# A change to a kernel

A Trainium2 kernel in Tile for eight cores. Each change is traced through the code before it is run; then its result is given, and at the end why.

## The inputs

From the reference program:

~~~python
kernel_name = 'mk_prb_d1_jaxref_r8_79b53e'
~~~

The reference program's inputs, by name, type and shape, before any split over the cores:

~~~text
L0_attn_x: bfloat16 [8, 256, 128]
L0_attn_norm_g: bfloat16 [128]
L0_attn_norm_b: bfloat16 [128]
L0_attn_Wq: bfloat16 [128, 1024]
L0_attn_Wkv: bfloat16 [128, 2048]
L0_attn_q_scale: bfloat16 [64]
L0_attn_k_scale: bfloat16 [64]
L0_attn_null_kv: bfloat16 [16, 4, 64]
L0_attn_Wout: bfloat16 [1024, 128]
L0_ffn_sg_w: bfloat16 [256, 128]
L0_ffn_su_w: bfloat16 [256, 128]
L0_ffn_sd_w: bfloat16 [128, 256]
L0_ffn_router_w: bfloat16 [8, 128]
L0_ffn_routing_bias: bfloat16 [8]
L0_ffn_wg: bfloat16 [8, 256, 128]
L0_ffn_wu: bfloat16 [8, 256, 128]
L0_ffn_wd: bfloat16 [8, 128, 256]
~~~

## The kernel

This version passes the check below.

~~~python
import math
import concourse.tile as tile
from concourse import bass, mybir
from concourse.kernels.custom_comms.mesh import tile_mesh_allgather_device
F32 = mybir.dt.float32
BF16 = mybir.dt.bfloat16
U16 = mybir.dt.uint16
ALU = mybir.AluOpType
ACT = mybir.ActivationFunctionType
AX = mybir.AxisListType
H, DH = 16, 64
EPS = 1e-5
def input_shard_spec():
    return {"L0_attn_x": (("core_a", "core_b", "hbm"), None, None)}
def _slopes():
    start = 2.0 ** (-(2.0 ** (-(math.log2(H) - 3))))
    return [start * start**i for i in range(H)]
ET = mybir.EngineType
ORDERED = {ET.PE, ET.Activation, ET.DVE, ET.Pool, ET.SP}
CEN = (64.0, 165.0)
def kernel(tc, ins, outs):
    nc = tc.nc
    out = outs[0]
    x = ins["L0_attn_x"]
    sl = _slopes()
    dram_w = nc.dram_tensor("w_rows", [16, 128], BF16)
    with (
        tc.sbuf_pool(name="const", bufs=1) as cp,
        tc.sbuf_pool(name="work", bufs=1) as wp,
        tc.sbuf_pool(name="rot", bufs=3) as rp,
        tc.psum_pool(name="ps", bufs=8) as ps,
        nc.allow_low_precision("bf16 operands for the tensor engine"),
        tc.manual_schedule(engines=ORDERED),
    ):
        def P(shape=(128, 512), dt=F32):
            return ps.tile(list(shape), dt, name="p", tag="p")
        x_sb = wp.tile([128, 2, 128], BF16, name="x_sb")
        nc.sync.dma_start(out=x_sb[:], in_=x[0].rearrange("(t p) d -> p t d", p=128))
        nc.scalar.preload_act_table_set("natural_log_exp_and_others")
        rw = wp.tile([8, 128], BF16, name="rw")
        nc.scalar.dma_start(out=rw[:], in_=ins["L0_ffn_router_w"][:, :])
        gb = wp.tile([128, 2], BF16, name="gb")
        nc.scalar.dma_start(out=gb[:, 0:1], in_=ins["L0_attn_norm_g"][:].unsqueeze(1))
        nc.scalar.dma_start(out=gb[:, 1:2], in_=ins["L0_attn_norm_b"][:].unsqueeze(1))
        wq = wp.tile([128, 1024], BF16, name="wq")
        wk = wp.tile([128, 1024], BF16, name="wk")
        wv = wp.tile([128, 1024], BF16, name="wv")
        nc.sync.dma_start(out=wq[:], in_=ins["L0_attn_Wq"][:, :])
        nc.sync.dma_start(out=wk[:], in_=ins["L0_attn_Wkv"][:, 0:1024])
        nc.sync.dma_start(out=wv[:], in_=ins["L0_attn_Wkv"][:, 1024:2048])
        qks = wp.tile([64, 2], BF16, name="qks")
        wgT = wp.tile([128, 1, 2304], BF16, name="wgT")
        wuT = wp.tile([128, 1, 2304], BF16, name="wuT")
        wdT = wp.tile([128, 2, 1152], BF16, name="wdT")
        wo = wp.tile([128, 8, 128], BF16, name="wo")
        for dst, wname, sname in ((wgT, "L0_ffn_wg", "L0_ffn_sg_w"), (wuT, "L0_ffn_wu", "L0_ffn_su_w")):
            nc.sync.dma_start_transpose(dst[:, :, 0:256], ins[sname][:, :])
            nc.sync.dma_start_transpose(dst[:, :, 256:2304], ins[wname].rearrange("e i h -> (e i) h"))
        zz = cp.tile([128, 512], BF16, name="zz")
        nc.vector.memset(zz[:], 0.0)
        idb = cp.tile([128, 128], BF16, name="idb")
        nc.gpsimd.affine_select(
            out=idb[:], in_=zz[:, 0:128], compare_op=ALU.not_equal, fill=1.0, base=0,
            pattern=[[-1, 128]], channel_multiplier=1,
        )
        def warm(n):
            pz = P()
            for _ in range(n):
                nc.tensor.matmul(pz[:], zz[:, 0:128], zz[:], start=True, stop=True)
        warm(4)
        one = cp.tile([128, 128], BF16, name="one")
        nc.vector.memset(one[:], 1.0)
        ones = cp.tile([128, 4, 32], BF16, name="ones")
        nc.vector.memset(ones[:], 0.0)
        for jj in range(4):
            for a in range(2):
                nc.vector.memset(ones[a * 64 : (a + 1) * 64, jj, 2 * jj + a : 2 * jj + a + 1], 1.0)
        ind = cp.tile([128, 4, 8], BF16, name="ind")
        nc.gpsimd.affine_select(out=ind[:], in_=zz[:, 0:32].rearrange("p (b r) -> p b r", b=4),
                                compare_op=ALU.not_equal, fill=2.0**8, base=0,
                                pattern=[[-32, 4], [-1, 8]], channel_multiplier=1)
        sel = cp.tile([128, 4, 8, 64], BF16, name="sel")
        nc.vector.tensor_copy(sel[:], ind[:].unsqueeze(3).to_broadcast([128, 4, 8, 64]))
        slo = cp.tile([128, 16], F32, name="slo")
        hid = cp.tile([128, 16], F32, name="hid")
        nc.gpsimd.iota(hid[:], pattern=[[1, 16]], base=1, channel_multiplier=0, allow_small_or_imprecise_dtypes=True)
        nc.scalar.activation(slo[:], hid[:], ACT.Exp, scale=math.log(sl[0]))
        pos = cp.tile([128, 4], F32, name="pos")
        for v, off in enumerate((-CEN[0], -CEN[1], 128.0 - CEN[1])):
            nc.gpsimd.iota(pos[:, v : v + 1], pattern=[[0, 1]], base=int(off), channel_multiplier=1,
                           allow_small_or_imprecise_dtypes=True)
        nc.vector.memset(pos[:, 3:4], CEN[0] - CEN[1])
        io = cp.tile([128, 8], F32, name="io")
        nc.gpsimd.iota(io[:], pattern=[[1, 8]], base=0, channel_multiplier=0, allow_small_or_imprecise_dtypes=True)
        pi = wp.tile([128, 2, 4], F32, name="pi")
        for g in range(4):
            nc.gpsimd.iota(pi[32 * g : 32 * (g + 1)], pattern=[[4 * int(CEN[0] - CEN[1]), 2], [-8, 4]],
                           base=-8 - 4 * int(CEN[0]), channel_multiplier=1, allow_small_or_imprecise_dtypes=True)
        rb = wp.tile([128, 8], BF16, name="rb")
        nc.gpsimd.dma_start(out=rb[:], in_=ins["L0_ffn_routing_bias"][:].partition_broadcast(128))
        nul = wp.tile([128, 128], BF16, name="nul")
        nc.gpsimd.memset(nul[:], 0.0)
        nc.gpsimd.dma_start(
            out=nul[0:128:4, :], in_=ins["L0_attn_null_kv"][:, :, :].rearrange("h (n c) d -> (h n) (c d)", n=2)
        )
        for n, nm in enumerate(("L0_attn_q_scale", "L0_attn_k_scale")):
            nc.gpsimd.dma_start(out=qks[:, n : n + 1], in_=ins[nm][:].unsqueeze(1))
        ns = wp.tile([128, 64], F32, name="ns")
        nn = wp.tile([128, 2], F32, name="nn")
        nk = wp.tile([128, 2, 64], BF16, name="nk")
        nkm = cp.tile([128, 2, 32], BF16, name="nkm")
        nkb = wp.tile([128, 4, 2, 32], BF16, name="nkb")
        pm = wp.tile([128, 2, 4], F32, name="pm")
        pq = wp.tile([128, 4], F32, name="pq")
        nva = wp.tile([128, 2, 4, 65], BF16, name="nva")
        pn = wp.tile([128, 256], BF16, name="pn")
        def null_masks_a():
            nc.gpsimd.memset(nkm[:], 1.0)
            for a in range(2):
                q = nkm[a * 64 : (a + 1) * 64]
                for base, s0 in ((-8 * a, 1), (8 * a + 7, -1)):
                    nc.gpsimd.affine_select(out=q, in_=q, compare_op=ALU.is_ge, fill=0.0, base=base,
                                            pattern=[[-16 * s0, 2], [s0, 32]], channel_multiplier=0)
        def null_masks_b():
            for g in range(4):
                b = slice(32 * g, 32 * (g + 1))
                nc.vector.tensor_tensor(pm[b], pi[b],
                                        slo[b, 4 * g : 4 * g + 4].unsqueeze(1).to_broadcast([32, 2, 4]), op=ALU.mult)
            nc.vector.tensor_scalar(pq[:], pi[:, 0, :], -8.0 - 4.0 * CEN[0], None, op0=ALU.is_equal)
            nc.vector.scalar_tensor_tensor(out=pq[:], in0=pi[:, 0, :], scalar=-4.0 - 4.0 * CEN[0], in1=pq[:],
                                           op0=ALU.is_equal, op1=ALU.add)
            nc.scalar.activation(pm[:], pm[:], ACT.Exp, scale=0.25)
        def null_keys_a():
            nc.vector.reduce_sum(nn[:, 0:1], ns[:], axis=AX.X)
            nc.vector.tensor_scalar(nn[:, 0:1], nn[:, 0:1], 1e-24, 2.0**16, op0=ALU.max, op1=ALU.mult)
        def null_keys_b():
            for a in range(2):
                nc.vector.tensor_scalar(nk[:, a, :], nul[:, 0:64], nn[:, 1:2], 2.0**8, op0=ALU.mult, op1=ALU.mult)
            pnk = P((128, 4, 32), BF16)
            nc.tensor.transpose(pnk[:].rearrange("p g c -> p (g c)"), nk[:].rearrange("p a d -> p (a d)"), idb[:])
            nc.vector.tensor_tensor(nkb[:], nkm[:].unsqueeze(1).to_broadcast([128, 4, 2, 32]),
                                    pnk[:].unsqueeze(2).to_broadcast([128, 4, 2, 32]), op=ALU.mult)
        def null_values():
            nc.gpsimd.tensor_tensor(pm[:], pm[:], pq[:].unsqueeze(1).to_broadcast([128, 2, 4]), op=ALU.mult)
            nc.gpsimd.tensor_copy(nva[:, :, :, 64:65], pm[:].unsqueeze(3))
            nc.gpsimd.tensor_tensor(nva[:, :, :, 0:64],
                                    nul[:, 64:128].unsqueeze(1).unsqueeze(1).to_broadcast([128, 2, 4, 64]),
                                    pm[:].unsqueeze(3).to_broadcast([128, 2, 4, 64]), op=ALU.mult)
        pxr = P((128, 2, 256), BF16)
        nc.tensor.transpose(pxr[:, 1, 0:8], rw[:], idb[0:8, 0:8])
        for t in range(2):
            nc.tensor.transpose(pxr[:, 0, t * 128 : (t + 1) * 128], x_sb[:, t, :], idb[:])
        xr = wp.tile([128, 2, 256], BF16, name="xr")
        nc.scalar.copy(xr[:, 0, :], pxr[:, 0, :])
        nc.scalar.copy(xr[:, 1, 0:8], pxr[:, 1, 0:8])
        pl = P((128, 3, 8))
        nc.tensor.matmul(pl[:, 2, :], one[:], xr[:, 1, 0:8], start=True, stop=True)
        for t in range(2):
            nc.tensor.matmul(pl[:, t, :], xr[:, 0, t * 128 : (t + 1) * 128], xr[:, 1, 0:8], start=False, stop=True,
                             skip_group_check=True)
        st = wp.tile([128, 2, 6], F32, name="st")
        mv = wp.tile([128, 2, 2], F32, name="mv")
        for t in range(2):
            nc.vector.bn_stats(st[:, t, :], x_sb[:, t, :])
        for t in range(2):
            nc.vector.bn_aggr(mv[:, t, :], st[:, t, :])
        vv = wp.tile([128, 2, 2], F32, name="vv")
        nc.vector.tensor_scalar(vv[:, 0, :], mv[:, :, 1], 1.0 + EPS, EPS * EPS, op0=ALU.mult, op1=ALU.add)
        nc.vector.tensor_scalar(vv[:, 1, :], mv[:, :, 1], EPS, None, op0=ALU.add)
        nc.scalar.activation(vv[:], vv[:], ACT.Ln)
        arg = cp.tile([128, 4, 16], F32, name="arg")
        nc.vector.tensor_tensor(arg[:], pos[:].unsqueeze(2).to_broadcast([128, 4, 16]),
                                slo[:].unsqueeze(1).to_broadcast([128, 4, 16]), op=ALU.mult)
        av = cp.tile([128, 4, 16], BF16, name="av")
        nc.scalar.activation(av[:], arg[:], ACT.Exp)
        null_masks_b()
        nc.gpsimd.tensor_tensor(ns[:], nul[:, 0:64], nul[:, 0:64], op=ALU.mult)
        null_values()
        qk8 = cp.tile([128, 1], F32, name="qk8")
        for a in range(2):
            nc.gpsimd.tensor_tensor(qk8[64 * a : 64 * a + 64], qks[:, 0:1], qks[:, 1:2], op=ALU.mult)
        nc.gpsimd.tensor_scalar(qk8[:], qk8[:], 8.0, None, op0=ALU.mult)
        null_masks_a()
        rs = wp.tile([128, 2, 2], F32, name="rs")
        nc.scalar.activation(rs[:], vv[:], ACT.Exp, scale=-0.5)
        gbf = wp.tile([128, 2], F32, name="gbf")
        nc.scalar.copy(gbf[:], gb[:])
        xqn = wp.tile([128, 2, 2, 128], BF16, name="xqn")
        xqT = wp.tile([128, 256], BF16, name="xqT")
        xnT = wp.tile([128, 256], BF16, name="xnT")
        pt = [P((128, 256), BF16) for _ in range(2)]
        for c in range(2):
            for t in range(2):
                nc.vector.tensor_scalar(xqn[:, c, t, :], x_sb[:, t, :], mv[:, t, 0:1], rs[:, c, t : t + 1],
                                        op0=ALU.subtract, op1=ALU.mult)
        for c in range(2):
            for t in range(2):
                nc.tensor.transpose(pt[c][:, t * 128 : (t + 1) * 128], xqn[:, c, t, :], idb[:])
        nc.scalar.copy(xnT[:], pt[1][:])
        nc.vector.tensor_scalar(xqT[:], pt[0][:], gbf[:, 0:1], gbf[:, 1:2], op0=ALU.mult, op1=ALU.add)
        rsum = wp.tile([128, 8], F32, name="rsum")
        nl = wp.tile([128, 2, 8], F32, name="nl")
        nc.vector.tensor_copy(rsum[:], pl[:, 2, :])
        for t in range(2):
            nc.vector.scalar_tensor_tensor(out=nl[:, t, :], in0=rsum[:], scalar=mv[:, t, 0:1], in1=pl[:, t, :],
                                           op0=ALU.mult, op1=ALU.subtract)
        for t in range(2):
            nc.vector.scalar_tensor_tensor(out=nl[:, t, :], in0=nl[:, t, :], scalar=rs[:, 1, t : t + 1], in1=rb[:],
                                           op0=ALU.mult, op1=ALU.subtract)
        prob = wp.tile([128, 2, 8], F32, name="prob")
        mx = wp.tile([128, 2, 8], F32, name="mx")
        mi = wp.tile([128, 2, 8], U16, name="mi")
        mf = wp.tile([128, 2, 2], F32, name="mf")
        sm = wp.tile([128, 2], F32, name="sm")
        tp = wp.tile([128, 2, 2], F32, name="tp")
        wr = wp.tile([128, 2, 2, 8], F32, name="wr")
        wt = wp.tile([128, 2, 8], BF16, name="wt")
        wrow = wp.tile([16, 128], BF16, name="wrow")
        wb = wp.tile([128, 2, 8, 128], BF16, name="wb")
        def router_a():
            nc.scalar.activation(nl[:], nl[:], ACT.Exp)
        def router_b():
            nc.vector.tensor_scalar(nl[:], nl[:], 1.0, None, op0=ALU.add)
            nc.vector.reciprocal(prob[:], nl[:])
        def router_b2():
            for t in range(2):
                nc.vector.max(mx[:, t, :], prob[:, t, :])
            for t in range(2):
                nc.vector.max_index(mi[:, t, :], mx[:, t, :], prob[:, t, :])
        def router_c():
            nc.gpsimd.tensor_tensor(sm[:], mx[:, :, 0], mx[:, :, 1], op=ALU.add)
            nc.gpsimd.tensor_copy(mf[:], mi[:, :, 0:2])
            nc.vector.reciprocal(sm[:], sm[:])
        def router_d():
            nc.gpsimd.tensor_tensor(tp[:], mx[:, :, 0:2], sm[:].unsqueeze(2).to_broadcast([128, 2, 2]), op=ALU.mult)
            for t in range(2):
                for k in range(2):
                    nc.gpsimd.tensor_scalar(wr[:, t, k, :], io[:], mf[:, t, k : k + 1], tp[:, t, k : k + 1],
                                            op0=ALU.is_equal, op1=ALU.mult)
            nc.gpsimd.tensor_tensor(wt[:], wr[:, :, 0, :], wr[:, :, 1, :], op=ALU.add)
        def router_e():
            pw = P((16, 128), BF16)
            nc.tensor.transpose(pw[:], wt[:].rearrange("p t e -> p (t e)"), idb[:])
            return pw
        def router_f(pw):
            nc.scalar.copy(wrow[:], pw[:])
            nc.sync.dma_start(out=dram_w[:, :], in_=wrow[:])
            nc.sync.dma_start(out=wb[:].rearrange("p t e n -> p (t e n)"),
                              in_=dram_w[:, :].rearrange("a b -> (a b)").partition_broadcast(128))
            nc.sync.dma_start_transpose(wdT[:, :, 0:128], ins["L0_ffn_sd_w"][:, :])
            nc.sync.dma_start_transpose(wdT[:, :, 128:1152], ins["L0_ffn_wd"].rearrange("e h i -> (e h) i"))
            nc.sync.dma_start(out=wo[:], in_=ins["L0_attn_Wout"].rearrange("(j p) d -> p j d", p=128))
        xw = wp.tile([128, 8, 256], BF16, name="xw")
        def weigh(e0, e1, eng):
            eng.tensor_tensor(
                xw[:, e0:e1, :].rearrange("p e (t n) -> p e t n", t=2),
                wb[:, :, e0:e1, :].rearrange("p t e n -> p e t n"),
                xnT[:].rearrange("p (t n) -> p t n", t=2).unsqueeze(1).to_broadcast([128, e1 - e0, 2, 128]),
                op=ALU.mult,
            )
        raw = {n: wp.tile([128, 8, 256], BF16, name=n + "raw") for n in "qk"}
        hat = {n: wp.tile([128, 8, 256], BF16, name=n + "hat") for n in "qk"}
        sqs = {n: wp.tile([128, 8, 256], BF16, name=n + "sq") for n in "qk"}
        qh, kh = hat["q"], hat["k"]
        def project(g):
            out_p = []
            for w, src in ((wq, xqT), (wk, xnT)):
                p = P((128, 2, 256))
                for j in (2 * g, 2 * g + 1):
                    nc.tensor.matmul(p[:, j % 2, :], w[:, j * 128 : (j + 1) * 128], src[:], start=True, stop=True)
                out_p.append(p)
            return out_p
        def evac(g, n, p):
            nc.scalar.copy(raw[n][:, 2 * g : 2 * g + 2, :], p[:])
        def square(g, n, eng):
            s = slice(2 * g, 2 * g + 2)
            if eng is nc.scalar:
                eng.activation(sqs[n][:, s, :], raw[n][:, s, :], ACT.Square)
                return
            eng.tensor_tensor(sqs[n][:, s, :], raw[n][:, s, :], raw[n][:, s, :], op=ALU.mult)
        rr = {}
        BATCH = ((0, 1), (2, 3), (4, 5, 6, 7))
        def norms(k):
            n2 = P((128, 128))
            pairs = BATCH[k]
            for j in pairs:
                for n in range(2):
                    for th in range(2):
                        b = 32 * (2 * n + th)
                        nc.tensor.matmul(n2[b : b + 32, :], ones[:, j - pairs[0], :],
                                         sqs["qk"[n]][:, j, th * 128 : (th + 1) * 128],
                                         start=(j == pairs[0]), stop=(j == pairs[-1]), skip_group_check=True,
                                         tile_position=(0, b))
            return n2
        def norm_clamp(k, n2):
            c = wp.tile([128, 128], F32, name=f"n2_{k}")
            nc.vector.tensor_scalar(c[:], n2[:], 1e-24, 2.0**16, op0=ALU.max, op1=ALU.mult)
            return c
        def norm_root(k, c):
            nc.scalar.activation(c[:], c[:], ACT.Ln)
            r = wp.tile([128, 128], BF16, name=f"r_{k}")
            nc.scalar.activation(r[:], c[:], ACT.Exp, scale=-0.5)
            rr[k] = r
        def spread(g, n):
            k = min(g, 2)
            p = P((128, 2, 256))
            for j in (2 * g, 2 * g + 1):
                jj = j - BATCH[k][0]
                for th in range(2):
                    nc.tensor.matmul(p[:, j % 2, th * 128 : (th + 1) * 128],
                                     sel[:, 2 * n + th, 2 * jj : 2 * jj + 2, :].rearrange("p a d -> p (a d)"),
                                     rr[k][:], start=True, stop=True)
            return p
        def scale(g, n, p):
            s = slice(2 * g, 2 * g + 2)
            if n == 0:
                nc.vector.scalar_tensor_tensor(out=qh[:, s, :], in0=raw["q"][:, s, :], scalar=qk8[:], in1=p[:],
                                               op0=ALU.mult, op1=ALU.mult)
            else:
                nc.vector.tensor_tensor(kh[:, s, :], raw["k"][:, s, :], p[:], op=ALU.mult)
        pr = wp.tile([128, 16, 384], BF16, name="pr")
        def scores(j):
            pp = [P(), P()]
            for c, k0, q0 in ((0, 0, 0), (256, 128, 128)):
                for a in range(2):
                    r = slice(a * 64, (a + 1) * 64)
                    nc.tensor.matmul(pp[a][:, c : c + 256 - q0], kh[r, j, k0 : k0 + 128], qh[r, j, q0:256],
                                     start=True, stop=True)
            return pp
        def numer(j, pp):
            for a in range(2):
                nc.scalar.activation(pr[:, 2 * j + a, :], pp[a][:, 0:384], ACT.Exp)
            s = slice(2 * j, 2 * j + 2)
            for c in (0, 256):
                nc.gpsimd.affine_select(out=pr[:, s, c : c + 128], in_=pr[:, s, c : c + 128],
                                        compare_op=ALU.is_ge, fill=0.0, base=0, pattern=[[0, 2], [1, 128]],
                                        channel_multiplier=-1)
        va = wp.tile([128, 3, 16, 65], BF16, name="va")
        def value_mm(kt, c):
            p = P((128, 8, 64))
            nc.tensor.matmul(p[:], xnT[:, kt * 128 : (kt + 1) * 128], wv[:, c * 512 : (c + 1) * 512],
                             start=True, stop=True)
            return p
        def value_ev(kt, c, p):
            s = slice(c * 8, (c + 1) * 8)
            nc.vector.tensor_tensor(va[:, 2 * kt, s, 0:64], p[:],
                                    av[:, 2 * kt, s].unsqueeze(2).to_broadcast([128, 8, 64]), op=ALU.mult)
        def nulls(half):
            p = P((128, 256))
            for jj in range(2):
                for g in (2 * half, 2 * half + 1):
                    nc.tensor.matmul(p[32 * g : 32 * (g + 1), :], nkb[:, g, jj, :], qh[:, 2 * g + jj, :],
                                     start=(jj == 0), stop=(jj == 1), skip_group_check=True,
                                     tile_position=(0, 32 * g))
            r = slice(64 * half, 64 * half + 64)
            nc.scalar.activation(pn[r], p[r], ACT.Exp)
        ob = wp.tile([128, 2, 16, 64], BF16, name="ob")
        def attend(g):
            h0, n = 4 * g, 4
            res = [P((128, n, 65)), P((128, n, 65))]
            for qt in range(2):
                nc.tensor.matmul(res[qt][:], pn[32 * g : 32 * g + 32, qt * 128 : (qt + 1) * 128],
                                 nva[32 * g : 32 * g + 32, qt], start=True, stop=False, skip_group_check=True,
                                 tile_position=(32 * g, 0))
            for qt in range(2):
                po = res[qt]
                blocks = [(0, 0)] if qt == 0 else [(1, 128), (2, 256)]
                for h in range(h0, h0 + n):
                    for v, c in blocks:
                        nc.tensor.matmul(po[:, h - h0, :], pr[:, h, c : c + 128], va[:, v, h, :], start=False,
                                         stop=(v, c) == blocks[-1], skip_group_check=True)
            return res
        def normalise(g, res):
            h0, n = 4 * g, 4
            rl = rp.tile([128, 2, 4], F32, name="rl")
            for qt in range(2):
                nc.vector.reciprocal(rl[:, qt, :], res[qt][:, :, 64])
            for qt in range(2):
                nc.vector.tensor_tensor(ob[:, qt, h0 : h0 + n, :], res[qt][:, :, 0:64],
                                        rl[:, qt, :].unsqueeze(2).to_broadcast([128, n, 64]), op=ALU.mult)
        hh = wp.tile([128, 9, 2, 256], BF16, name="hh")
        pf = {}
        def up(e):
            pg = P((128, 2, 256))
            pu = P((128, 2, 256))
            for i in range(2):
                c = slice(e * 256 + i * 128, e * 256 + (i + 1) * 128)
                nc.tensor.matmul(pg[:, i, :], wgT[:, 0, c], xnT[:], start=True, stop=True)
            for i in range(2):
                c = slice(e * 256 + i * 128, e * 256 + (i + 1) * 128)
                nc.tensor.matmul(pu[:, i, :], wuT[:, 0, c], xnT[:] if e == 0 else xw[:, e - 1, :],
                                 start=True, stop=True)
            return pg, pu
        def gate(e, p):
            sg = rp.tile([128, 2, 256], BF16, name="sg")
            nc.scalar.activation(sg[:], p[0][:], ACT.Silu)
            nc.vector.tensor_tensor(hh[:, e], p[1][:], sg[:], op=ALU.mult)
        def down(e):
            if e == 0:
                pf[0] = P((128, 2, 128))
            for t in range(2):
                for i in range(2):
                    nc.tensor.matmul(pf[0][:, t, :], hh[:, e, i, t * 128 : (t + 1) * 128],
                                     wdT[:, i, e * 128 : (e + 1) * 128], start=(e == 0 and t == 0 and i == 0),
                                     stop=(e == 8 and i == 1), skip_group_check=True)
        xa = wp.tile([128, 2, 128], F32, name="xa")
        def attn_tr(qt):
            pt = P((128, 8, 128), BF16)
            for j in range(8):
                nc.tensor.transpose(pt[:, j, :], ob[:, qt, 2 * j : 2 * j + 2, :].rearrange("p h d -> p (h d)"), idb[:])
            ot = rp.tile([128, 8, 128], BF16, name="ot")
            nc.scalar.copy(ot[:], pt[:])
            return ot
        def attn_mm(qt, ot):
            pa = P((128, 128))
            for j in range(8):
                nc.tensor.matmul(pa[:], ot[:, j, :], wo[:, j, :], start=(j == 0), stop=(j == 7))
            nc.vector.tensor_tensor(xa[:, qt, :], pa[:], x_sb[:, qt, :], op=ALU.add)
        for v in (0, 2):
            nc.gpsimd.tensor_copy(va[:, v, :, 64:65], av[:, v, :].unsqueeze(2))
        p0 = project(0)
        p1 = project(1)
        p2 = project(2)
        evac(0, "q", p0[0])
        evac(0, "k", p0[1])
        router_a()
        null_keys_a()
        evac(1, "q", p1[0])
        evac(1, "k", p1[1])
        square(0, "q", nc.vector)
        square(0, "k", nc.vector)
        n20 = norms(0)
        router_b()
        square(1, "q", nc.vector)
        c0 = norm_clamp(0, n20)
        nc.scalar.activation(nn[:, 0:1], nn[:, 0:1], ACT.Ln)
        evac(2, "q", p2[0])
        norm_root(0, c0)
        square(1, "k", nc.vector)
        router_b2()
        router_c()
        n21 = norms(1)
        c1 = norm_clamp(1, n21)
        nc.scalar.activation(nn[:, 1:2], nn[:, 0:1], ACT.Exp, scale=-0.5)
        evac(2, "k", p2[1])
        s0q = spread(0, 0)
        s0k = spread(0, 1)
        p3 = project(3)
        scale(0, 0, s0q)
        router_d()
        scale(0, 1, s0k)
        norm_root(1, c1)
        s1q = spread(1, 0)
        s1k = spread(1, 1)
        evac(3, "k", p3[1])
        evac(3, "q", p3[0])
        square(2, "k", nc.gpsimd)
        square(2, "q", nc.scalar)
        square(3, "q", nc.scalar)
        sc0 = scores(0)
        sc1 = scores(1)
        numer(0, sc0)
        scale(1, 0, s1q)
        square(3, "k", nc.vector)
        scale(1, 1, s1k)
        pw = router_e()
        router_f(pw)
        numer(1, sc1)
        v00 = value_mm(0, 0)
        value_ev(0, 0, v00)
        n22 = norms(2)
        c2 = norm_clamp(2, n22)
        norm_root(2, c2)
        sc2 = scores(2)
        null_keys_b()
        numer(2, sc2)
        v01 = value_mm(0, 1)
        value_ev(0, 1, v01)
        sc3 = scores(3)
        numer(3, sc3)
        s2q = spread(2, 0)
        s2k = spread(2, 1)
        scale(2, 0, s2q)
        scale(2, 1, s2k)
        nulls(0)
        s3q = spread(3, 0)
        s3k = spread(3, 1)
        sc4 = scores(4)
        weigh(0, 1, nc.gpsimd)
        numer(4, sc4)
        nc.vector.tensor_tensor(va[:, 1], va[:, 0], av[:, 3, :].unsqueeze(2).to_broadcast([128, 16, 65]),
                                op=ALU.mult)
        sc5 = scores(5)
        scale(3, 0, s3q)
        scale(3, 1, s3k)
        numer(5, sc5)
        v10 = value_mm(1, 0)
        value_ev(1, 0, v10)
        sc6 = scores(6)
        sc7 = scores(7)
        numer(6, sc6)
        v11 = value_mm(1, 1)
        value_ev(1, 1, v11)
        nulls(1)
        numer(7, sc7)
        weigh(1, 2, nc.gpsimd)
        weigh(2, 4, nc.gpsimd)
        at0 = attend(0)
        normalise(0, at0)
        at1 = attend(1)
        normalise(1, at1)
        weigh(4, 6, nc.gpsimd)
        weigh(6, 8, nc.gpsimd)
        u0 = up(0)
        at2 = attend(2)
        normalise(2, at2)
        gate(0, u0)
        at3 = attend(3)
        normalise(3, at3)
        u1 = up(1)
        gate(1, u1)
        u2 = up(2)
        gate(2, u2)
        t0 = attn_tr(0)
        u3 = up(3)
        down(0)
        t1 = attn_tr(1)
        gate(3, u3)
        down(1)
        u4 = up(4)
        attn_mm(0, t0)
        gate(4, u4)
        down(2)
        u5 = up(5)
        attn_mm(1, t1)
        gate(5, u5)
        down(3)
        for e in range(6, 9):
            u = up(e)
            gate(e, u)
            down(e - 2)
        down(7)
        down(8)
        mine = wp.tile([128, 2, 128], BF16, name="mine")
        nc.vector.tensor_tensor(mine[:], pf[0][:], xa[:], op=ALU.add)
        every = wp.tile([128, 8, 256], BF16, name="every")
        tile_mesh_allgather_device(tc, every[:], mine[:].rearrange("p t d -> p (t d)"), "R p f -> S p R f",
                                   replica_groups=[list(range(8))])
        for r in range(8):
            eng = nc.sync if r % 2 == 0 else nc.scalar
            eng.dma_start(out=out[r].rearrange("(t p) d -> p t d", p=128),
                          in_=every[:, r, :].rearrange("p (t d) -> p t d", t=2))
~~~

## The check

Each version is built for the chip and then run in the instruction-level simulator with its race detector on. The run must end, and the outputs must be finite and agree with the reference within bounds. A version can fail by a data race, a semaphore race, a deadlock, NaN or inf, wrong values, a read of memory that it has not written, or a refusal by the build. The simulator fills memory that was never written with NaN and refuses most reads of bytes that still belong to an earlier tile. Tile gives a tile its slot at its first write; tiles of one tag take their slots in the order in which the code first writes them, while other ready work may be reordered; a deadlock over slots is found when the kernel is built. The race detector takes semaphore waits and drains, with what follows from them, as order. Queue order serves between TensorE's matmuls and transposes, except in the row-tile case below; on another engine it does not order a compute instruction's write after an earlier compute instruction's read, whatever the distance. It also counts as data races, when nothing orders them, two engines on one PSUM bank and 32-partition quadrant, reads included; two matmuls from different row tiles of one tiling mode into one bank and quadrant; and two Pool instructions in which different Q7 cores both read or both write the same 16 partitions, the cores being counted from each operand's start partition. A wait on an engine's compute instruction covers its earlier compute instructions. Most reads of SBUF or PSUM bytes last written under another tensor's name are refused, padding included.

## Change 1, to the kernel above

~~~diff
--- before.py
+++ after.py
@@ -5,6 +5,7 @@
 F32 = mybir.dt.float32
 BF16 = mybir.dt.bfloat16
 U16 = mybir.dt.uint16
+I32 = mybir.dt.int32
 ALU = mybir.AluOpType
 ACT = mybir.ActivationFunctionType
 AX = mybir.AxisListType
@@ -112,7 +113,8 @@
         nkb = wp.tile([128, 4, 2, 32], BF16, name="nkb")
         pm = wp.tile([128, 2, 4], F32, name="pm")
         pq = wp.tile([128, 4], F32, name="pq")
-        nva = wp.tile([128, 2, 4, 65], BF16, name="nva")
+        nvx = wp.tile([128, 2, 262], BF16, name="nvx")
+        nva = nvx[:, :, 0:260].rearrange("p q (h d) -> p q h d", d=65)
         pn = wp.tile([128, 256], BF16, name="pn")
         def null_masks_a():
             nc.gpsimd.memset(nkm[:], 1.0)
@@ -143,6 +145,7 @@
         def null_values():
             nc.gpsimd.tensor_tensor(pm[:], pm[:], pq[:].unsqueeze(1).to_broadcast([128, 2, 4]), op=ALU.mult)
             nc.gpsimd.tensor_copy(nva[:, :, :, 64:65], pm[:].unsqueeze(3))
+            nc.gpsimd.tensor_copy(nvx[:, 1, 260:262], pq[:, 0:2])
             nc.gpsimd.tensor_tensor(nva[:, :, :, 0:64],
                                     nul[:, 64:128].unsqueeze(1).unsqueeze(1).to_broadcast([128, 2, 4, 64]),
                                     pm[:].unsqueeze(3).to_broadcast([128, 2, 4, 64]), op=ALU.mult)
@@ -249,7 +252,10 @@
                               in_=dram_w[:, :].rearrange("a b -> (a b)").partition_broadcast(128))
             nc.sync.dma_start_transpose(wdT[:, :, 0:128], ins["L0_ffn_sd_w"][:, :])
             nc.sync.dma_start_transpose(wdT[:, :, 128:1152], ins["L0_ffn_wd"].rearrange("e h i -> (e h) i"))
+            nc.sync.dma_start(out=nv0[:].rearrange("n (h d) -> n h d", d=64),
+                              in_=ins["L0_attn_null_kv"].rearrange("h (n c) d -> n c h d", n=2)[:, 1])
             nc.sync.dma_start(out=wo[:], in_=ins["L0_attn_Wout"].rearrange("(j p) d -> p j d", p=128))
+        nv0 = wp.tile([2, 1024], BF16, name="nv0")
         xw = wp.tile([128, 8, 256], BF16, name="xw")
         def weigh(e0, e1, eng):
             eng.tensor_tensor(
@@ -355,29 +361,38 @@
             r = slice(64 * half, 64 * half + 64)
             nc.scalar.activation(pn[r], p[r], ACT.Exp)
         ob = wp.tile([128, 2, 16, 64], BF16, name="ob")
+        rl = wp.tile([128, 2, 16], F32, name="rl")
+        ez = wp.tile([128, 2], F32, name="ez")
         def attend(g):
             h0, n = 4 * g, 4
-            res = [P((128, n, 65)), P((128, n, 65))]
+            res = [P((128, 264)), P((128, 264))]
+            view = [t[:, 0:260].rearrange("p (h d) -> p h d", d=65) for t in res]
             for qt in range(2):
-                nc.tensor.matmul(res[qt][:], pn[32 * g : 32 * g + 32, qt * 128 : (qt + 1) * 128],
-                                 nva[32 * g : 32 * g + 32, qt], start=True, stop=False, skip_group_check=True,
+                c = 262 if g == 0 and qt == 1 else 260
+                nc.tensor.matmul(res[qt][:, 0:c], pn[32 * g : 32 * g + 32, qt * 128 : (qt + 1) * 128],
+                                 nvx[32 * g : 32 * g + 32, qt, 0:c], start=True, stop=False, skip_group_check=True,
                                  tile_position=(32 * g, 0))
             for qt in range(2):
-                po = res[qt]
                 blocks = [(0, 0)] if qt == 0 else [(1, 128), (2, 256)]
                 for h in range(h0, h0 + n):
                     for v, c in blocks:
-                        nc.tensor.matmul(po[:, h - h0, :], pr[:, h, c : c + 128], va[:, v, h, :], start=False,
+                        nc.tensor.matmul(view[qt][:, h - h0, :], pr[:, h, c : c + 128], va[:, v, h, :], start=False,
                                          stop=(v, c) == blocks[-1], skip_group_check=True)
-            return res
-        def normalise(g, res):
+            if g == 0:
+                for h in range(2):
+                    nc.tensor.matmul(res[1][:, 260 + h : 261 + h], pr[:, h, 128:256], one[:, 0:1], start=False,
+                                     stop=True, skip_group_check=True)
+            return view, res[1]
+        def normalise(g, at):
+            res, last = at
             h0, n = 4 * g, 4
-            rl = rp.tile([128, 2, 4], F32, name="rl")
             for qt in range(2):
-                nc.vector.reciprocal(rl[:, qt, :], res[qt][:, :, 64])
+                nc.vector.reciprocal(rl[:, qt, h0 : h0 + 4], res[qt][:, :, 64])
+            if g == 0:
+                nc.vector.tensor_tensor(ez[:], last[:, 260:262], rl[:, 1, 0:2], op=ALU.mult)
             for qt in range(2):
                 nc.vector.tensor_tensor(ob[:, qt, h0 : h0 + n, :], res[qt][:, :, 0:64],
-                                        rl[:, qt, :].unsqueeze(2).to_broadcast([128, n, 64]), op=ALU.mult)
+                                        rl[:, qt, h0 : h0 + 4].unsqueeze(2).to_broadcast([128, n, 64]), op=ALU.mult)
         hh = wp.tile([128, 9, 2, 256], BF16, name="hh")
         pf = {}
         def up(e):
@@ -404,18 +419,96 @@
                                      wdT[:, i, e * 128 : (e + 1) * 128], start=(e == 0 and t == 0 and i == 0),
                                      stop=(e == 8 and i == 1), skip_group_check=True)
         xa = wp.tile([128, 2, 128], F32, name="xa")
-        def attn_tr(qt):
-            pt = P((128, 8, 128), BF16)
+        xs = wp.tile([128, 2], F32, name="xs")
+        def attn_tr(qt, pt=None):
+            pt = pt or P((128, 8, 128), BF16)
             for j in range(8):
                 nc.tensor.transpose(pt[:, j, :], ob[:, qt, 2 * j : 2 * j + 2, :].rearrange("p h d -> p (h d)"), idb[:])
             ot = rp.tile([128, 8, 128], BF16, name="ot")
             nc.scalar.copy(ot[:], pt[:])
             return ot
-        def attn_mm(qt, ot):
-            pa = P((128, 128))
+        def attn_mm(qt, ot, pa=None):
+            pa = pa or P()
+            pa = pa[:, 0:128]
             for j in range(8):
-                nc.tensor.matmul(pa[:], ot[:, j, :], wo[:, j, :], start=(j == 0), stop=(j == 7))
-            nc.vector.tensor_tensor(xa[:, qt, :], pa[:], x_sb[:, qt, :], op=ALU.add)
+                nc.tensor.matmul(pa, ot[:, j, :], wo[:, j, :], start=(j == 0), stop=(j == 7))
+            nc.vector.scalar_tensor_tensor(out=xa[:, qt, :], in0=pa, scalar=1.0, in1=x_sb[:, qt, :],
+                                           op0=ALU.mult, op1=ALU.add, accum_out=xs[:, qt : qt + 1])
+        flags = wp.tile([128, 68], BF16, name="flags")
+        zr = wp.tile([128, 2, 16], F32, name="zr")
+        cnt = wp.tile([1, 1], I32, name="cnt")
+        def check_rows():
+            nc.gpsimd.tensor_tensor(zr[:], rl[:], av[:, 0:3:2, :], op=ALU.mult)
+            nc.gpsimd.tensor_scalar(flags[:, 0:32], zr[:].rearrange("p t h -> p (t h)"), math.exp(72.0), None,
+                                    op0=ALU.is_le)
+            nc.gpsimd.tensor_scalar(flags[:, 32:64], rl[:].rearrange("p t h -> p (t h)"), 2e-38, None, op0=ALU.is_ge)
+            nc.gpsimd.tensor_scalar(flags[:, 64:66], ez[:], math.exp(60.0), None, op0=ALU.is_le)
+        def check_out():
+            nc.gpsimd.tensor_scalar(flags[:, 66:68], xs[:], 0.0, 0.0, op0=ALU.mult, op1=ALU.is_equal)
+        def check_sum():
+            pc = P((1, 68))
+            nc.tensor.matmul(pc[:], one[:, 0:1], flags[:], start=True, stop=True)
+            return pc
+        def check_count(pc):
+            nc.vector.reduce_sum(cnt[:], pc[:], axis=AX.X)
+        def exact_attention():
+            ps2, po2 = [P(), P()], [P(), P()]
+            pt2 = [P((128, 8, 128), BF16) for _ in range(2)]
+            kx = wp.tile([128, 8, 258], BF16, name="kx")
+            xe = wp.tile([128, 258], BF16, name="xe")
+            vx = wp.tile([128, 3, 1024], BF16, name="vx")
+            dist = wp.tile([128, 2, 258], F32, name="dist")
+            nc.vector.tensor_copy(kx[:, :, 2:258], kh[:])
+            for a in range(2):
+                for jj in range(2):
+                    c0 = 8 * (2 * jj + a)
+                    nc.vector.tensor_copy(
+                        kx[64 * a : 64 * a + 64].rearrange("p (g j) c -> p g j c", j=2)[:, :, jj, 0:2],
+                        nkb[64 * a : 64 * a + 64, :, jj, c0 : c0 + 8 : 4])
+            nc.vector.memset(xe[:, 0:2], 0.0)
+            nc.vector.tensor_copy(xe[:, 2:258], xnT[:])
+            for c, m in ((0, 128), (1, 128), (2, 2)):
+                for b in range(2):
+                    p = ps2[b]
+                    nc.tensor.matmul(p[0:m, :], xe[:, 128 * c : 128 * c + m], wv[:, 512 * b : 512 * b + 512],
+                                     start=True, stop=True)
+                    nc.scalar.copy(vx[0:m, c, 512 * b : 512 * b + 512], p[0:m, :])
+            nc.scalar.copy(vx[0:2, 0, :], nv0[:])
+            for qt in range(2):
+                nc.gpsimd.iota(dist[:, qt, :], pattern=[[1, 258]], base=-2 - 128 * qt, channel_multiplier=-1,
+                               allow_small_or_imprecise_dtypes=True)
+                nc.gpsimd.affine_select(out=dist[:, qt, :], in_=dist[:, qt, :], compare_op=ALU.is_ge, fill=-1e30,
+                                        base=2 + 128 * qt, pattern=[[-1, 258]], channel_multiplier=1)
+            for h in range(H):
+                j, r = h // 2, slice(64 * (h % 2), 64 * (h % 2) + 64)
+                for qt in range(2):
+                    n = 130 + 128 * qt
+                    p = ps2[qt]
+                    nc.tensor.matmul(p[:, 0:n], qh[r, j, 128 * qt : 128 * qt + 128], kx[r, j, 0:n], start=True,
+                                     stop=True)
+                    sb = rp.tile([128, 258], F32, name="fs")
+                    nc.vector.scalar_tensor_tensor(out=sb[:, 0:n], in0=dist[:, qt, 0:n], scalar=sl[h], in1=p[:, 0:n],
+                                                   op0=ALU.mult, op1=ALU.add)
+                    fm = rp.tile([128, 2], F32, name="fm")
+                    nc.vector.reduce_max(fm[:, 0:1], sb[:, 0:n], axis=AX.X)
+                    nc.vector.tensor_scalar(fm[:, 0:1], fm[:, 0:1], -1.0, None, op0=ALU.mult)
+                    fp = rp.tile([128, 258], BF16, name="fp")
+                    nc.scalar.activation(fp[:, 0:n], sb[:, 0:n], ACT.Exp, bias=fm[:, 0:1], accum_out=fm[:, 1:2])
+                    ptr = pt2[qt]
+                    fT = rp.tile([128, 3, 128], BF16, name="fT")
+                    chunks = [(c, 128) for c in range(1 + qt)] + [(1 + qt, 2)]
+                    for c, m in chunks:
+                        nc.tensor.transpose(ptr[0:m, c, :], fp[:, 128 * c : 128 * c + m], idb[:])
+                    nc.scalar.copy(fT[:, 0 : 1 + qt, :], ptr[:, 0 : 1 + qt, :])
+                    nc.scalar.copy(fT[0:2, 1 + qt, :], ptr[0:2, 1 + qt, :])
+                    po = po2[qt][:, 0:64]
+                    for c, m in chunks:
+                        nc.tensor.matmul(po, fT[0:m, c, :], vx[0:m, c, 64 * h : 64 * h + 64], start=(c == 0),
+                                         stop=(m == 2))
+                    nc.vector.reciprocal(fm[:, 1:2], fm[:, 1:2])
+                    nc.vector.tensor_scalar(ob[:, qt, h, :], po, fm[:, 1:2], None, op0=ALU.mult)
+            for qt in range(2):
+                attn_mm(qt, attn_tr(qt, pt2[qt]), po2[qt])
         for v in (0, 2):
             nc.gpsimd.tensor_copy(va[:, v, :, 64:65], av[:, v, :].unsqueeze(2))
         p0 = project(0)
@@ -517,6 +610,7 @@
         gate(0, u0)
         at3 = attend(3)
         normalise(3, at3)
+        check_rows()
         u1 = up(1)
         gate(1, u1)
         u2 = up(2)
@@ -534,13 +628,20 @@
         u5 = up(5)
         attn_mm(1, t1)
         gate(5, u5)
+        check_out()
         down(3)
         for e in range(6, 9):
             u = up(e)
             gate(e, u)
             down(e - 2)
+            if e == 6:
+                pc = check_sum()
+                check_count(pc)
         down(7)
         down(8)
+        good = nc.values_load(cnt[:], min_val=0, max_val=68 * 128)
+        with tc.If(good != 68 * 128, preferred_fallthrough_block=False):
+            exact_attention()
         mine = wp.tile([128, 2, 128], BF16, name="mine")
         nc.vector.tensor_tensor(mine[:], pf[0][:], xa[:], op=ALU.add)
         every = wp.tile([128, 8, 256], BF16, name="every")
~~~

### Trace

1. The diff, in order.
 - `I32` is added.
 - `nva` becomes a view of `nvx` [128,2,262], and `null_values` also copies `pq[:, 0:2]` into `nvx[:, 1, 260:262]`.
 - `router_f` gains a load of `nv0` [2,1024].
 - `attend` uses [128,264] PSUM tiles, two extra columns for g=0, and two extra matmuls. `rl` becomes one work tile [128,2,16], and `ez` is new.
 - `attn_tr` and `attn_mm` accept a given PSUM tile, and `attn_mm` accumulates into `xs`.
 - `flags`, `zr`, `cnt`, four check helpers and `exact_attention` are added.
 - The schedule gains the checks, a `values_load` and a `tc.If` ahead of `mine`.

2. `nvx`: are all bytes read by the PE written? Columns 0:260 hold 4×65. Column 64 of each head comes from `pm`, and columns 0..63 come from the `nul` product, for both qt. Columns 260:262 are written only at qt=1. The matmul reads `nvx[..., qt, 0:c]` with c=262 only for g=0, qt=1, and 260 otherwise, so the unwritten columns of qt=0 are never read. `pq` is written by VectorE in `null_masks_b`, called before `null_values`. All the new Pool operands start at partition 0, so each Q7 core keeps its own 16 partitions.

3. `attend(0)`: the tile is 264×4 = 1056 bytes, one bank. For qt=1 the start matmul covers columns 0:262, clears the bank's bits, and sets those of columns 0..261. The later `start=False` matmuls to `view[1][:, h]` add. The two new ones to columns 260 and 261 add onto the null part. The Trainium skill's PSUM page states that a matmul without the first flag adds where the bit is set, which is so here. Columns 262 and 263 are never read. The operands of the new pair are `pr[:, h, 128:256]`, written in `numer(0)`, and `one[:, 0:1]`; out is [128,1]. The row-tile change from 32 rows to 128 stands in the same place as before, and the added pair uses the full array like its neighbours.

4. `normalise`: `rl[:, qt, h0:h0+4]` is written once per g, so after g=3 all 16 heads are present for both qt. `ez` multiplies a PSUM operand by an SBUF one, which keeps to one PSUM tensor input. `res` is released after the last of these reads, all issued in the same call.

5. `attn_mm`: `scalar_tensor_tensor` computes pa*1.0 + x, equal to the earlier add, and its accumulator output gives a [128,1] sum for each qt. `pa or P()` with None allocates; the slice 0:128 holds 512 bytes, still one bank. Each new result has its own `xs` column.

6. The flags. Columns 0:32, 32:64, 64:66 and 66:68 are all written, 68 in total, by Pool from SBUF sources. Is `check_rows` fed? It follows `normalise(3)`, and `av[:, 0:3:2, :]` has shape [128,2,16] like `rl`. `check_out` follows `attn_mm(1)`, with both `xs` columns in place. `pc` is [1,68] from lhsT [128,1] and rhs [128,68]; each entry is at most 128, exact in fp32. The sum goes to int32 under the low-precision permission, at most 8704, which equals the upper bound given to `values_load`.

7. Would the flags all be one for ordinary data? The first slope is 2^-0.5. Row p of tile 0 has a denominator of at least its diagonal term, av[p]·exp(score), so rl·av is about exp(-score), far below e^72. For tile 1, position 128 gives exp(0.707·(−37)), about e^-26; a sum of about 130 exponentials over that is near e^31 plus a score term, below e^60. Denominators stay far under 5e37. With finite `xs`, `xs*0 == 0` is 1. The count is then 8704 and the branch is skipped.

8. PSUM slots near the checks: `pf[0]` holds one of 8 from `down(0)` on. Around e=6, `u` takes two and `pc` one. The `pc` matmul waits on Pool, which waits on the VectorE add of `attn_mm(1)`, whose matmuls came earlier on PE. VectorE's `check_count` follows `gate(6)`, whose operands precede it on PE. No wait points back, so no cycle forms.

9. The branch must still build. It takes `ps2`, `po2` and `pt2`, six slots, with `pf[0]` seven of 8; `u8` and `pc` have had their last reads. The final `attn_tr` and `attn_mm` receive `pt2` and `po2`, so no further bank is needed. In SBUF it adds about 13 KiB of work tiles and under 8 KiB of rotating ones; the large tiles listed in the kernel come to roughly 100 KiB, so the space is not close.

10. Branch shapes. `nkb[64a.., :, jj, c0:c0+8:4]` is [64,4,2], matching the `kx` view. The null rows sit at 8h+4n within 32, so c0 = 8·(2jj+a) is the right head. Column chunks for qt=0 are (0,128),(1,2), n=130; for qt=1 they are (0,128),(1,128),(2,2), n=258. `xe` chunk 2 is columns 256:258, and `vx[0:2, 2]` is written. Rows 0:2 of chunk 0 are then replaced by `nv0`. `dist` is col−2−128qt−p, giving nulls positions −2 and −1, as `pi` does. Transposes write bf16 into bf16 tiles. Matmul operands share partitions 64(h%2).

11. `nv0` load: the source view "n c h d" at c=1 is [2,16,64], matching the destination view; SBUF dim 0 is the partition. The tile is created before `router_f` is called, and its only read is in the branch.

12. Does the skip path lose anything? `xa` is written by `attn_mm` before the `If`, `mine` reads it afterwards, and Tile's tracking covers both writers. `cnt` is written by VectorE before the registers load it, and that dependency runs through a tile. What the builder does with a conditional inside the manual schedule is not printed.

13. Weighing: no step found a fault. The riskiest new access is the accumulation into columns 260 and 261, closed by the start matmul of width c=262. The remaining doubt is the build of the conditional and its register load. The forecast is that the branch is skipped, the outputs match the earlier ones, and the version passes.

Verdict before the run: it passes the check (chance of passing: 72 in 100).

### Result

The version passed the check.

## Why change 1 passed

A near version deadlocked:

~~~text
concourse.bass_interp.DeadlockException: Deadlock detected!
Tile p_854 (needed by I-842, BassTileConditionalBlock from kernel.py::640) is waiting for a slot of tag 'p' (without tag= or offset=, a tile's tag is its name) of pool 'ps' (bufs=8); only 1 of that tag's slots is held (by p_708), but this control-flow block can't start until as many are free as its body uses.
If the tiles on a line above must be live at the same time, raise bufs= for their tag or give some of them another tag.
Core 0, ins I-1596, InstTensorTensor from kernel.py::643 deadlocked waiting for instruction I-1594, InstTensorScalarPtr from kernel.py::434 to complete in instruction I-1596
[cut]
~~~

From that version to this one:

~~~diff
--- before.py
+++ after.py
@@ -421,6 +421,6 @@
         xa = wp.tile([128, 2, 128], F32, name="xa")
         xs = wp.tile([128, 2], F32, name="xs")
-        def attn_tr(qt):
-            pt = P((128, 8, 128), BF16)
+        def attn_tr(qt, pt=None):
+            pt = pt or P((128, 8, 128), BF16)
             for j in range(8):
                 nc.tensor.transpose(pt[:, j, :], ob[:, qt, 2 * j : 2 * j + 2, :].rearrange("p h d -> p (h d)"), idb[:])
@@ -428,9 +428,10 @@
             nc.scalar.copy(ot[:], pt[:])
             return ot
-        def attn_mm(qt, ot):
-            pa = P((128, 128))
+        def attn_mm(qt, ot, pa=None):
+            pa = pa or P()
+            pa = pa[:, 0:128]
             for j in range(8):
-                nc.tensor.matmul(pa[:], ot[:, j, :], wo[:, j, :], start=(j == 0), stop=(j == 7))
-            nc.vector.scalar_tensor_tensor(out=xa[:, qt, :], in0=pa[:], scalar=1.0, in1=x_sb[:, qt, :],
+                nc.tensor.matmul(pa, ot[:, j, :], wo[:, j, :], start=(j == 0), stop=(j == 7))
+            nc.vector.scalar_tensor_tensor(out=xa[:, qt, :], in0=pa, scalar=1.0, in1=x_sb[:, qt, :],
                                            op0=ALU.mult, op1=ALU.add, accum_out=xs[:, qt : qt + 1])
         flags = wp.tile([128, 68], BF16, name="flags")
@@ -452,4 +453,6 @@
             nc.vector.reduce_sum(cnt[:], pc[:], axis=AX.X)
         def exact_attention():
+            ps2, po2 = [P(), P()], [P(), P()]
+            pt2 = [P((128, 8, 128), BF16) for _ in range(2)]
             kx = wp.tile([128, 8, 258], BF16, name="kx")
             xe = wp.tile([128, 258], BF16, name="xe")
@@ -467,5 +470,5 @@
             for c, m in ((0, 128), (1, 128), (2, 2)):
                 for b in range(2):
-                    p = P()
+                    p = ps2[b]
                     nc.tensor.matmul(p[0:m, :], xe[:, 128 * c : 128 * c + m], wv[:, 512 * b : 512 * b + 512],
                                      start=True, stop=True)
@@ -481,5 +484,5 @@
                 for qt in range(2):
                     n = 130 + 128 * qt
-                    p = P((128, 258))
+                    p = ps2[qt]
                     nc.tensor.matmul(p[:, 0:n], qh[r, j, 128 * qt : 128 * qt + 128], kx[r, j, 0:n], start=True,
                                      stop=True)
@@ -492,5 +495,5 @@
                     fp = rp.tile([128, 258], BF16, name="fp")
                     nc.scalar.activation(fp[:, 0:n], sb[:, 0:n], ACT.Exp, bias=fm[:, 0:1], accum_out=fm[:, 1:2])
-                    ptr = P((128, 3, 128), BF16)
+                    ptr = pt2[qt]
                     fT = rp.tile([128, 3, 128], BF16, name="fT")
                     chunks = [(c, 128) for c in range(1 + qt)] + [(1 + qt, 2)]
@@ -499,12 +502,12 @@
                     nc.scalar.copy(fT[:, 0 : 1 + qt, :], ptr[:, 0 : 1 + qt, :])
                     nc.scalar.copy(fT[0:2, 1 + qt, :], ptr[0:2, 1 + qt, :])
-                    po = P((128, 64))
+                    po = po2[qt][:, 0:64]
                     for c, m in chunks:
-                        nc.tensor.matmul(po[:], fT[0:m, c, :], vx[0:m, c, 64 * h : 64 * h + 64], start=(c == 0),
+                        nc.tensor.matmul(po, fT[0:m, c, :], vx[0:m, c, 64 * h : 64 * h + 64], start=(c == 0),
                                          stop=(m == 2))
                     nc.vector.reciprocal(fm[:, 1:2], fm[:, 1:2])
-                    nc.vector.tensor_scalar(ob[:, qt, h, :], po[:], fm[:, 1:2], None, op0=ALU.mult)
+                    nc.vector.tensor_scalar(ob[:, qt, h, :], po, fm[:, 1:2], None, op0=ALU.mult)
             for qt in range(2):
-                attn_mm(qt, attn_tr(qt))
+                attn_mm(qt, attn_tr(qt, pt2[qt]), po2[qt])
         for v in (0, 2):
             nc.gpsimd.tensor_copy(va[:, v, :, 64:65], av[:, v, :].unsqueeze(2))
~~~

The easiest place to break is the PSUM demand of the `tc.If` body while `pf[0]` is still live. `pf[0]` is first written in `down(0)` and last read after the join by `nc.vector.tensor_tensor(mine[:], pf[0][:], xa[:], op=ALU.add)`, so one of the 8 slots of tag `p` stays held across the block.

The near version called `P()` afresh inside the body: 6 times in the value loop, 96 in the head loop, 4 in the last loop, 106 tiles in all. Its message gives the deciding rule: the block "can't start until as many are free as its body uses", with only one slot held, by `p_708`. That is likely `pf[0]`. With 7 of 8 slots free the block still could not start, so the body's demand came to all 8, though the message does not print the number. I-1596 is likely the `mine` add, waiting on I-1594, likely the `xa` write of the body's `attn_mm`.

Here `ps2, po2 = [P(), P()], [P(), P()]` and `pt2` fix the body at six tiles, reused throughout, and `attn_mm(qt, attn_tr(qt, pt2[qt]), po2[qt])` adds none. Six plus one is 7 of 8, so the block can start. The near failure came at build time, so it gave no program.

On a chip. No chip run of this version is shown, and a pass in the simulator leaves that open.

The trace in hindsight. Step 9 decided it: "six slots, with `pf[0]` seven of 8" is the right count, and it notes that the final calls receive `pt2` and `po2`. It did not state the rule that the whole body's demand must be free before the block starts; that comes from the message. 

Step 12 left open the conditional inside the manual schedule, and step 13 its build and register load; the pass settles these for the build. Step 13 called columns 260 and 261 the riskiest access, while the near version failed over the block's slots. Step 7 estimated a full count, so a skipped branch; the pass does not show which way the branch went, and the body's values on a taken branch are not shown.

To carry over. When a conditional block is added to a Tile kernel, count for each tag the pool slots its whole body uses and add those held by other tiles that are read after the join, because the block starts only when the slots that its new tiles need are free.
